# A change to a kernel

A Trainium2 kernel in raw Bass. Each change is traced through the code before it is run; then its result is given, and at the end why.

## The inputs

From the reference program:

~~~python
kernel_name = 'mk_conv_attn_hybrid_d4_conv_nchw96_3a7fa9'
~~~

The reference program's inputs, by name, type and shape:

~~~text
x: float32 [64, 96, 28, 28]
L0_conv_r_w1: float32 [24, 96]
L0_conv_r_b1: float32 [24]
L0_conv_r_w2: float32 [4, 24]
L0_conv_r_b2: float32 [4]
L0_conv_exp_w: float32 [576, 96]
L0_conv_bn1_g: float32 [576]
L0_conv_bn1_b: float32 [576]
L0_conv_bn1_m: float32 [576]
L0_conv_bn1_v: float32 [576]
L0_conv_dw_w: float32 [4, 576, 5, 5]
L0_conv_bn2_g: float32 [576]
L0_conv_bn2_b: float32 [576]
L0_conv_bn2_m: float32 [576]
L0_conv_bn2_v: float32 [576]
L0_conv_se_w1: float32 [24, 576]
L0_conv_se_b1: float32 [24]
L0_conv_se_w2: float32 [576, 24]
L0_conv_se_b2: float32 [576]
L0_conv_pw_w: float32 [4, 96, 576]
L0_conv_bn3_g: float32 [96]
L0_conv_bn3_b: float32 [96]
L0_conv_bn3_m: float32 [96]
L0_conv_bn3_v: float32 [96]
L1_conv_W_in: float32 [96, 384]
L1_conv_b_in: float32 [384]
L1_conv_w_dw: float32 [192, 1, 3, 3]
L1_conv_b_dw: float32 [192]
L1_conv_A_log: float32 [768, 16]
L1_conv_Dp: float32 [768]
L1_conv_W_x: float32 [768, 38]
L1_conv_W_delta: float32 [6, 768]
L1_conv_b_delta: float32 [768]
L1_conv_ln_g: float32 [192]
L1_conv_ln_b: float32 [192]
L1_conv_W_out: float32 [192, 96]
L2_attn_w1: float32 [192, 96]
L2_attn_bn1_gamma: float32 [192]
L2_attn_bn1_beta: float32 [192]
L2_attn_bn1_mean: float32 [192]
L2_attn_bn1_var: float32 [192]
L2_attn_r: float32 [192, 192]
L2_attn_i: float32 [192, 192]
L2_attn_rb: float32 [192]
L2_attn_ib: float32 [192]
L2_attn_w2: float32 [96, 192]
L2_attn_bn2_gamma: float32 [96]
L2_attn_bn2_beta: float32 [96]
L2_attn_bn2_mean: float32 [96]
L2_attn_bn2_var: float32 [96]
L2_ffn_W1: float32 [384, 96]
L2_ffn_b1: float32 [384]
L2_ffn_W2: float32 [96, 384]
L2_ffn_b2: float32 [96]
L3_attn_Wqkv: float32 [96, 288]
L3_attn_bqkv: float32 [288]
L3_attn_Wff: float32 [96, 96]
L3_attn_bff: float32 [96]
L3_ffn_W1: float32 [384, 96]
L3_ffn_b1: float32 [384]
L3_ffn_W2: float32 [96, 384]
L3_ffn_b2: float32 [96]
~~~

## The kernel

This version passes the check below. Parts that the changes do not touch are left out, as marked.

~~~python
import concourse.bass as bass
from concourse import mybir
from contextlib import ExitStack
F32 = mybir.dt.float32
F16 = mybir.dt.float16
F8 = mybir.dt.float8e5
ALU = mybir.AluOpType
ACT = mybir.ActivationFunctionType
C = 96
HW = 28
L = HW * HW
HALF = L // 2
E = 4
HID = 6 * C
T0 = 5
RHID = 24
TAPS = 25
CHUNK = 5
DRING = 2
D2 = 192
NS = 16
DR = 6
NK = 6
KS = (0, 1, 3, 4, 2, 5)
DECAYS = 3
PAIRS = 4
SLOTS = 2
UNITS = [(g, n, k) for g, ks in ((0, (0, 1, 3, 4)), (1, (2, 5))) for n in range(NS) for k in ks]
NU = len(UNITS)
HH = 192
FT = 99
FQ = 4
FN = FQ * FT
HFF = 384
SETUP_LINKS = 49
HEAD_LINKS = 11
MAIN_LINKS = 13
STATS_LINKS = 3
TAIL_LINKS = 6
DVE_LINKS = HEAD_LINKS + MAIN_LINKS + TAIL_LINKS
TK = 112
NT = L // TK
class Signal:
    def __init__(self, sem, per):
        self.sem, self.per = sem, per
    def at(self, i, count=None):
        return i * self.per + (self.per if count is None else count)
def later(i):
    return not (isinstance(i, int) and i == 0)
END = 1000
HEAD_AT = 0
CHUNK_AT = 3.50
CHUNK_HOP = 1.788
GATES_AT = 74.0
TAIL_AT = ((0, 0.0), (6, 11.5), (11, 16.4), (16, 21.5), (20, 35.0), (25, 39.7), (32, 46.5),
           (40, 54.4), (48, 64.8), (56, 74.2), (62, 78.1), (70, 85.0), (78, 91.6))
def tail_at(n):
    for (n0, at0), (n1, at1) in zip(TAIL_AT, TAIL_AT[1:]):
        if n <= n1:
            return at0 + (at1 - at0) * (n - n0) / (n1 - n0)
def chunk_at(q, h=0):
    return CHUNK_AT + CHUNK_HOP * (min(2 * q, q + 20) + h)
def go_on(steps, at):
    for s in steps:
        while s.at <= at:
            s.next()
class Beside:
    def __init__(self, steps):
        self.steps, self.at = steps, -END
        self.next()
    def next(self):
        self.at = next(self.steps, END + 1)
class Chain:
    def __init__(self, eng, sem, per):
        self.eng, self.sem, self.per, self.at, self.base = eng, sem, per, 0, 0
    def link(self, ins, alone=None):
        self.at += 1
        ins.then_inc(self.sem, 1)
        value = self.base + self.at
        self.eng.wait_ge(self.sem, value)
        if alone is not None:
            alone()
def build(nc, NB, A):
    ctx = ExitStack()
    with ctx:
        def sb(name, shape, dt=F32):
            return ctx.enter_context(nc.sbuf_tensor(name, shape, dt))
        def ps(name, cols):
            return ctx.enter_context(nc.psum_tensor(name, [128, cols], F32))
        def sig(name, per=1):
            return Signal(ctx.enter_context(nc.semaphore(name)), per)
        D = [ps("pair0", 1024), ps("pair1", 1024)]
        Y = ps("scan_sum", 1024)
        P = [ps("bank0", 512), ps("bank1", 512)]
        T = [D[0][:, 0:512], D[0][:, 512:1024]]
        X = [D[1][:, 0:512], D[1][:, 512:1024]]
        ident = sb("ident", [128, 128])
# ... lines 98 to 101 left out
        mean192 = sb("mean192", [128, 128])
        cosm = sb("cosm", [FT, FQ, FN])
        sinm = sb("sinm", [FT, FQ, FN])
        expT = sb("expT", [C, HID])
        dww = sb("dww", [128, E, T0 * TAPS])
        pww = sb("pww", [128, E, T0 * C])
        seT1 = sb("seT1", [128, T0, RHID])
        seT2 = sb("seT2", [RHID, T0, 128])
        rT1 = sb("rT1", [C, RHID])
        rT2 = sb("rT2", [RHID, E])
        rb1 = sb("rb1", [RHID, 1])
        rb2 = sb("rb2", [128, E])
        seb1 = sb("seb1", [RHID, 1])
        seb2 = sb("seb2", [128, T0])
        bn1 = sb("bn1", [128, 4, T0])
        bn2 = sb("bn2", [128, 4, T0])
        bn3 = sb("bn3", [C, 4, 1])
        rw = sb("rw", [128, NB, E])
        win = sb("win", [C, 4, 128])
        b_in = sb("b_in", [128, 4])
        w3 = sb("w3", [128, 2 * 9])
        b3 = sb("b3", [128, 2])
# ... lines 124 to 154 left out
        kern = sb("kern", [128, T0 * TAPS])
        pwm = sb("pwm", [128, T0 * C])
        wpw = pwm[:, :].rearrange("p (t c) -> p t c", t=T0)
        dg = sb("dg", [128, DRING, CHUNK, 128])
        pad = [sb(f"pad{b}", [128, 32, 32]) for b in range(2)]
        pad4 = sb("pad4", [128, 18, 32])
        dwo = sb("dwo", [128, 4, L])
        dwo4 = sb("dwo4", [128, HALF])
        rT2b = dwo[0:RHID, 0, 0:E * 128].rearrange("p (e n) -> p e n", e=E)
        ssum = sb("ssum", [128, 9])
        zse = sb("zse", [RHID, 1])
        scp = sb("scp", [128, T0])
        sc = sb("sc", [128, T0])
        x1 = sb("x1", [C, L])
        st = sb("st", [C, 2, 6])
# ... lines 170 to 184 left out
        t2 = sb("t2", [C, L])
# ... lines 186 to 199 left out
        bc_dram = nc.dram_tensor("bc_rows", [2 * NS, L], F32).ap()
# ... lines 201 to 203 left out
        rw_c = sig("rw_current")
        kern_r, pwm_r = sig("kernels_mixed"), sig("pointwise_mixed")
        diag_r, diag_u = sig("diagonals_built", 25), sig("diagonals_used", 20)
        exp_d, pad_r = sig("expanded", 9), sig("padded", 10)
        dw_d, dwo_r = sig("depthwise_summed", 9), sig("depthwise_out", 9)
        z_mm, z_r, sc_mm, sc_a, sc_r = sig("se_hidden_mm"), sig("se_hidden"), sig("se_gate_mm"), sig("se_gate_in"), sig("se_gate")
        wpw_r, pw_d, xb_r, x1_r = sig("pointwise_gated"), sig("pointwise_mm", 2), sig("x_biased"), sig("x1_ready", 2)
        g_pw, s_cpool = sig("group_power"), sig("constants_pool")
        x_left = sig("x_left")
        g_in, g_mm, g_ve, g_rs, xn1_r = sig("group_stats"), sig("group_mm"), sig("group_var"), sig("group_rstd"), sig("xn1_ready")
        win_mm, p3z, p3_r, c3_mm, xc_r = sig("in_proj", 2), sig("borders_zero"), sig("conv_in", 2), sig("conv3_mm"), sig("conv_out", 2)
        dbl_mm, dbl_r, bc_st = sig("dbl_mm"), sig("dbl_ready"), sig("bc_stored", 16)
        c3_v = sig("conv3_dve")
# ... lines 217 to 239 left out
        loads = []
        def param(dst, src):
            loads.append((dst, src))
        def bc(ap, p):
            return ap.partition_broadcast(p)
# ... lines 245 to 265 left out
            param(stageb[f], A[f"f{f}b1"])
            param(stagec[f], A[f"f{f}b2"])
        PARAMS = 16 * len(loads)
        xg = A["x"].rearrange("b c l -> c b l")
        PG = min(4, NB)
        pstage = [delta[0:C, 0:PG, :], du[0:C, 0:PG, :]]
        pooled = sb("pooled", [C, NB])
        hdn = xin[0:RHID, 0:NB]
        lg = w[4][:, 0:E * NB].rearrange("p (e b) -> p e b", e=E)
        le = w[3][:, 0:E * NB].rearrange("p (e b) -> p e b", e=E)
        lmax = w[2][:, 8:8 + NB]
        def u_of(k):
            t = xcB if k in (2, 5) else xcA
            return t[:, :] if k < 3 else t[:, ::-1]
        def last_unit(q):
            return max(j for j, (g, n, _) in enumerate(UNITS) if turn(g, n) == q)
        def turn(g, n):
            return g * NS + n
        def sample_of(t, i):
            return t[i, :, :] if isinstance(i, int) else t[bass.ds(i, 1), :, :].rearrange("b c l -> (b c) l")
        @block.sync
        def _(sp):
            for dst, src in loads:
                sp.dma_start(dst, src).then_inc(s_par.sem, 16)
            for b in range(NB // PG):
                if b >= 2:
                    sp.wait_ge(s_prepool.sem, b - 1)
                sp.dma_start(pstage[b % 2], xg[:, b * PG:(b + 1) * PG, :]).then_inc(s_pre[b % 2].sem, 16)
            def load_x(i):
                if later(i):
                    sp.wait_ge(x_left.sem, x_left.at(i, 0))
                sp.dma_start(xin[:, :], sample_of(A["x"], i)).then_inc(x_in.sem, 16)
            def rows(i):
                sp.wait_ge(dbl_r.sem, dbl_r.at(i))
                sp.dma_start(bc_dram, dbl[DR:DR + 2 * NS, :]).then_inc(bc_st.sem, 16)
                sp.wait_ge(bc_st.sem, bc_st.at(i))
                for q in range(2 * NS + 1):
                    if q < 2 * NS:
                        s, n = q % SLOTS, q % NS
                        if q >= SLOTS:
                            sp.wait_ge(drive_r.sem, drive_r.at(i, last_unit(q - SLOTS) + 1))
                        sp.dma_start(Bb[:, s, :], bc_dram[n, :].partition_broadcast(128)).then_inc(b_ld[s].sem, 16)
                    if q >= 1:
                        s, n = (q - 1) % SLOTS, (q - 1) % NS
                        if q - 1 >= SLOTS:
                            sp.wait_ge(prod_r.sem, prod_r.at(i, last_unit(q - 1 - SLOTS) + 1))
                        sp.dma_start(Cb[:, s, :], bc_dram[NS + n, :].partition_broadcast(128)).then_inc(c_ld[s].sem, 16)
            def store(i):
                sp.wait_ge(o_r.sem, o_r.at(i))
                sp.dma_start(sample_of(A["out"], i), t2[:, :]).then_inc(out_st.sem, 16)
            sp.wait_ge(s_prep.sem, 2)
            load_x(0)
            load_x(1)
            rows(0)
            with sp.Fori(1, NB - 1) as i:
                load_x(i + 1)
                rows(i)
                store(i - 1)
            rows(NB - 1)
            store(NB - 2)
            store(NB - 1)
            sp.wait_ge(out_st.sem, out_st.at(NB - 1))
        @block.tensor
        def _(pe):
            def alone(b=0):
                pe.matmul(T[b][0:1, 0:1], ident[:, 0:1], ident[:, 0:1], start=True, stop=True)
            def mm(out, lhsT, rhs, start=True, stop=True):
                return pe.matmul(out, lhsT, rhs, start=start, stop=stop)
            pe.wait_ge(s_setup.sem, 1)
            mm(P[0][0:RHID, 0:NB], rT1[:, :], pooled[:, :]).then_inc(s_prep.sem, 1)
            pe.wait_ge(s_prea.sem, 2)
            for e in range(E):
# ... lines 338 to 341 left out
            def expand_first(i):
                pe.wait_ge(x_in.sem, x_in.at(i))
                if later(i):
                    pe.wait_ge(p3_r.sem, p3_r.at(i - 1))
                for h in range(2):
                    mm(P[h][:, 0:HALF], expT[:, 0:128], xin[:, h * HALF:(h + 1) * HALF]).then_inc(exp_d.sem, 1)
            def expand(i, t):
                if t == 4:
                    pe.wait_ge(pad_r.sem, pad_r.at(i, 7))
                    mm(X[0][0:64, 0:448], expT[:, 512:576], xin[:, 0:448])
                    mm(X[0][64:128, 0:448], expT[:, 512:576], xin[:, L - 448:L]).then_inc(exp_d.sem, 1)
                    return
                if t == 1 and later(i):
                    pe.wait_ge(dl_c.sem, dl_c.at(i - 1))
                for h in range(2):
                    if t >= 2:
                        pe.wait_ge(pad_r.sem, pad_r.at(i, 2 * t - 1 + h))
                    mm(X[h][:, 0:HALF], expT[:, 128 * t:128 * t + 128], xin[:, h * HALF:(h + 1) * HALF]).then_inc(exp_d.sem, 1)
            def depthwise(i, t):
                for c in range(TAPS // CHUNK):
                    q = t * (TAPS // CHUNK) + c
                    for h in range(2 if t < 4 else 1):
                        yield chunk_at(q, h)
                        if h == 0:
                            pe.wait_ge(pad_r.sem, pad_r.at(i, 2 * t + 2 if t < 4 else 10))
                            pe.wait_ge(diag_r.sem, diag_r.at(i, q + 1))
                        if c == 0 and t >= 1:
                            pe.wait_ge(dwo_r.sem, dwo_r.at(i, 2 * t - 1 + h))
                        for a in range(CHUNK):
                            tap = c * CHUNK + a
                            dy, dx = tap // 5, tap % 5
                            src = (pad[t % 2][:, 14 * h + dy:14 * h + dy + 14, dx:dx + HW] if t < 4
                                   else pad4[:, dy:dy + 14, dx:dx + HW])
                            last = mm(P[h][:, 0:HALF], dg[:, q % DRING, a, :], src, start=tap == 0, stop=tap == TAPS - 1)
                        if c == TAPS // CHUNK - 1:
                            last.then_inc(dw_d.sem, 1)
                    if c < TAPS // CHUNK - 1:
                        last.then_inc(diag_u.sem, 1)
                    if c == 2 and t + 2 < T0:
                        yield chunk_at(q, 1) + 0.5
                        expand(i, t + 2)
            def head(i):
                yield HEAD_AT
                expand(i, 1)
                for t in range(T0):
                    yield from depthwise(i, t)
                yield chunk_at(25)
                pe.wait_ge(dwo_r.sem, dwo_r.at(i))
                for n in range(9):
                    last = mm(P[0][0:RHID, 0:1], seT1[:, n // 2, :], ssum[:, n:n + 1], start=n == 0, stop=n == 8)
                last.then_inc(z_mm.sem, 1)
                yield chunk_at(25) + 1
                pe.wait_ge(z_r.sem, z_r.at(i))
                for t in range(T0):
                    last = mm(P[1][:, t:t + 1], seT2[:, t, :], zse[:, :])
                last.then_inc(sc_mm.sem, 1)
                yield chunk_at(25) + 3.5
                pe.wait_ge(wpw_r.sem, wpw_r.at(i))
                for h in range(2):
                    for t in range(4):
                        mm(P[h][0:C, 0:HALF], wpw[:, t, :], dwo[:, t, h * HALF:(h + 1) * HALF], start=t == 0, stop=False)
                    mm(P[h][0:C, 0:HALF], wpw[64 * h:64 * h + 64, 4, :], dwo4[64 * h:64 * h + 64, :], start=False).then_inc(pw_d.sem, 1)
            def pair(out, lhsT, rhs, start=True, stop=True, rows=128):
                for h in range(2):
                    last = mm(out[0:rows, 512 * h:512 * h + HALF], lhsT, rhs(h), start=start, stop=stop)
                return last
            def halves(t):
                return lambda h: t[:, h * HALF:(h + 1) * HALF]
            def stats(i):
                pe.wait_ge(g_in.sem, g_in.at(i))
                mm(P[0][0:C, 0:2], group[:, :], gst[:, 0:2]).then_inc(g_mm.sem, 1)
            def project(i):
                pe.wait_ge(xn1_r.sem, xn1_r.at(i))
                if later(i):
                    pe.wait_ge(ln1_l.sem, ln1_l.at(i, 0))
                pair(D[1], win[:, 0, :], halves(xn1)).then_inc(win_mm.sem, 1)
                for h in range(2):
                    last = mm(P[h][:, 0:HALF], win[:, 1, :], xn1[:, h * HALF:(h + 1) * HALF])
                last.then_inc(win_mm.sem, 1)
            def pre(i, ahead):
                pe.wait_ge(p3_r.sem, p3_r.at(i, 2))
                src = pad3[1].rearrange("p (y x) -> p y x", x=30)
# ... lines 424 to 439 left out
                for m, k in enumerate(KS):
                    if m >= 2:
                        pe.wait_ge(dl_c.sem, dl_c.at(i, m - 1))
                    pair(D[m % 2], wdl[:, k, :], lambda h: dbl[0:DR, h * HALF:(h + 1) * HALF]).then_inc(dl_mm.sem, 1)
            def scan(i, *between):
                for j, (g, n, k) in enumerate(UNITS):
                    if j % 4 == 3:
# ... lines 447 to 452 left out
                        wgt, rows = (ident[:, :], 128) if g == 0 else (fold[:, :], 64)
                        pair(Y, wgt, halves(prod[:, (j // 2 - 1) % PAIRS, :]), start=first, stop=final, rows=rows).then_inc(summed.sem, 1)
                    go_on(between, j + 4.75)
                go_on(between, END)
            def gates(i, ahead):
                for b, rows in enumerate((128, 64)):
                    yield GATES_AT + 2 * b
                    if b == 0 and ahead:
                        pe.wait_ge(pad_r.sem, pad_r.at(i + 1))
                    elif b == 0:
                        pe.wait_ge(dl_c.sem, dl_c.at(i))
                    else:
                        pe.wait_ge(sz_r.sem, sz_r.at(i, 1))
                    pair(D[1], win[:, 2 + b, 0:rows], halves(xn1), rows=rows).then_inc(z_mm1.sem, 1)
            def post(i, ahead):
                if later(i):
                    pe.wait_ge(o_16.sem, o_16.at(i, 0))
                pe.wait_ge(yB_r.sem, yB_r.at(i))
                pair(D[0], mean192[:, :], halves(yA), stop=False)
                pair(D[0], mean192[0:64, :], halves(yB), start=False).then_inc(m1_mm.sem, 1)
                if ahead:
                    stats(i + 1)
                pe.wait_ge(sq1_r.sem, sq1_r.at(i))
                pe.wait_ge(sz_r.sem, sz_r.at(i))
                pair(D[1], mean192[:, :], halves(sqA), stop=False)
                pair(D[1], mean192[0:64, :], halves(sqB), start=False).then_inc(v1_mm.sem, 1)
                if ahead:
                    project(i + 1)
                pe.wait_ge(yn_r.sem, yn_r.at(i, 1))
                pair(D[0], wout[:, 0, :], halves(yA), stop=False, rows=C)
                pe.wait_ge(yn_r.sem, yn_r.at(i))
                pair(D[0], wout[0:64, 1, :], halves(yB), start=False, rows=C).then_inc(o1_mm.sem, 1)
            def norm(i, at, n, read, counts):
                yield tail_at(at)
                for h in range(2):
                    pe.wait_ge(read.sem, read.at(i, counts[h]))
                    mm(T[h][0:C, 0:HALF], mean96[:, :], t2[:, h * HALF:(h + 1) * HALF]).then_inc(lm.sem, 1)
                yield tail_at(at + 3)
                for h in range(2):
                    pe.wait_ge(lq.sem, lq.at(i, 2 * n + h + 1))
                    mm(T[h][0:C, 0:HALF], mean96[:, :], w[1][0:C, h * HALF:(h + 1) * HALF]).then_inc(lv.sem, 1)
# ... lines 494 to 555 left out
            def attention(i):
# ... lines 557 to 571 left out
                for n, (lhsT, rhs, rows, cols) in enumerate(steps):
                    yield tail_at(52 + 2 * n)
                    pe.wait_ge(sm_r.sem, sm_r.at(i, n + 1))
                    mm(T[(n + 1) % 2][0:rows, 0:cols], lhsT[:, :], rhs[:, :]).then_inc(sm_mm.sem, 1)
                yield tail_at(60)
                pe.wait_ge(sm_r.sem, sm_r.at(i, 5))
                for h in (1, 0):
                    mm(T[h][0:C, 0:HALF], zz[:, :], xa[:, h * HALF:(h + 1) * HALF]).then_inc(a_mm.sem, 1)
            def tail(i, scanned=None):
                yield from mixer(i, scanned)
                yield from ffn(i, 0, 26)
                yield from attention(i)
                yield from ffn(i, 1, 62)
            def sample(i, ahead, *between):
                pre(i, ahead)
                scan(i, *between, Beside(gates(i, ahead)))
                post(i, ahead)
# ... lines 589 to 597 left out
        def two(t, rows=128):
            return t.rearrange("p (h c) -> p h c", h=2)
        def banks(t, rows=128):
            return t[0:rows, :].rearrange("p (h c) -> p h c", h=2)[:, :, 0:HALF]
        @block.scalar
        def _(act):
            chain = Chain(act, act_s.sem, 1)
            def ac(out, in_, f, bias=0.0, scale=1.0, **more):
                return act.activation(out, in_, f, bias=bias, scale=scale, **more)
            act.wait_ge(s_par.sem, PARAMS)
# ... lines 608 to 614 left out
            act.wait_ge(s_prep.sem, 1)
            ac(hdn, P[0][0:RHID, 0:NB], ACT.Relu, bias=rb1[:, :], scale=1.0 / L).then_inc(s_prea.sem, 1)
            act.wait_ge(s_setup.sem, 2)
            ac(le, lg, ACT.Exp).then_inc(s_prea.sem, 1)
            def padded(i, t):
                if t < 4:
                    for h in range(2):
                        act.wait_ge(exp_d.sem, exp_d.at(i, 2 * t + h + 1))
                        if t >= 2:
                            act.wait_ge(dw_d.sem, dw_d.at(i, 2 * (t - 1)))
                        ac(pad[t % 2][:, 2 + 14 * h:16 + 14 * h, 2:30], (P if t == 0 else X)[h][:, 0:HALF].rearrange("p (y x) -> p y x", x=HW), ACT.Silu,
                           bias=bn1[:, 1, t:t + 1], scale=bn1[:, 0, t:t + 1]).then_inc(pad_r.sem, 1)
                else:
                    act.wait_ge(exp_d.sem, exp_d.at(i, 9))
                    for h in range(2):
                        q = slice(64 * h, 64 * h + 64)
                        ac(pad4[q, 2 - 2 * h:18 - 2 * h, 2:30], X[0][q, 0:448].rearrange("p (y x) -> p y x", x=HW), ACT.Silu,
                           bias=bn1[q, 1, 4:5], scale=bn1[q, 0, 4:5]).then_inc(pad_r.sem, 1)
            def head(i):
                yield HEAD_AT + 0.6
                padded(i, 1)
                for t in range(T0):
                    for h in range(2 if t < 4 else 1):
                        yield chunk_at(5 * t + 4, h) + 0.9
                        act.wait_ge(dw_d.sem, dw_d.at(i, 2 * t + h + 1))
                        out = dwo[:, t, h * HALF:(h + 1) * HALF] if t < 4 else dwo4[:, :]
                        ac(out, P[h][:, 0:HALF], ACT.Silu, bias=bn2[:, 1, t:t + 1], scale=bn2[:, 0, t:t + 1],
                           accum_out=ssum[:, 2 * t + h:2 * t + h + 1]).then_inc(dwo_r.sem, 1)
                    if t + 2 < T0:
                        yield chunk_at(5 * t + 4, 1) + 1.4
                        padded(i, t + 2)
                yield chunk_at(25) + 0.6
                act.wait_ge(z_mm.sem, z_mm.at(i))
                ac(zse[:, :], P[0][0:RHID, 0:1], ACT.Silu, bias=seb1[:, :], scale=1.0 / L).then_inc(z_r.sem, 1)
                yield chunk_at(25) + 2.2
                act.wait_ge(sc_a.sem, sc_a.at(i))
                ac(sc[:, :], scp[:, :], ACT.Sigmoid).then_inc(sc_r.sem, 1)
                ac(xin[:, :], xin[:, :], ACT.Identity, bias=bn3[:, 1, :]).then_inc(xb_r.sem, 1)
            def padded3(i):
                for b, src in enumerate(([D[1][:, 0:512], D[1][:, 512:1024]], P)):
                    act.wait_ge(win_mm.sem, win_mm.at(i, b + 1))
                    act.wait_ge(p3z.sem, p3z.at(i))
                    dst = pad3[b].rearrange("p (y x) -> p y x", x=30)
                    for h in range(2):
                        last = ac(dst[:, 1 + 14 * h:15 + 14 * h, 1:29], src[h][:, 0:HALF].rearrange("p (y x) -> p y x", x=HW),
                                  ACT.Identity, bias=b_in[:, b:b + 1])
                    last.then_inc(p3_r.sem, 1)
            def pre(i, ahead):
                act.wait_ge(c3_v.sem, c3_v.at(i))
                ac(xcA[:, :], xcA[:, :], ACT.Silu, bias=b3[:, 0:1]).then_inc(xc_r.sem, 1)
                act.wait_ge(c3_mm.sem, c3_mm.at(i))
                ac(two(xcB[:, :]), banks(D[1]), ACT.Silu, bias=b3[:, 1:2]).then_inc(xc_r.sem, 1)
                act.wait_ge(dbl_mm.sem, dbl_mm.at(i))
                ac(two(dbl[:, :]), banks(D[0], DR + 2 * NS), ACT.Copy).then_inc(dbl_r.sem, 1)
                if ahead:
                    padded(i + 1, 0)
                softplus(i, 0, 4)
            def softplus(i, first, end):
                for m in range(first, end):
                    act.wait_ge(dl_c.sem, dl_c.at(i, m + 1))
                    ac(du[:, KS[m], :], delta[:, KS[m], :], ACT.Abs).then_inc(dl_a.sem, 1)
                for m in range(first, end):
                    act.wait_ge(dl_a.sem, dl_a.at(i, m + 1))
                    ac(du[:, KS[m], :], du[:, KS[m], :], ACT.Exp, scale=-1.0).then_inc(dl_e.sem, 1)
                for m in range(first, end):
                    act.wait_ge(dl_e.sem, dl_e.at(i, m + 1))
                    ac(du[:, KS[m], :], du[:, KS[m], :], ACT.Ln, bias=eps[:, 3:4]).then_inc(dl_l.sem, 1)
            def scan(i, *between):
                for j, (g, n, k) in enumerate(UNITS):
                    go_on(between, j - 3)
                    if j == 6:
                        softplus(i, 4, NK)
                    if n == 0:
                        act.wait_ge(dl_r.sem, dl_r.at(i, KS.index(k) + 1))
                    if j >= DECAYS:
                        act.wait_ge(state_r.sem, state_r.at(i, j - DECAYS + 1))
                    ac(decay[:, j % DECAYS, :], delta[:, k, :], ACT.Exp, scale=alog[:, k, n:n + 1]).then_inc(decay_r.sem, 1)
                go_on(between, END)
            def gates(i):
                for b, (t, rows) in enumerate(((szA, 128), (szB, 64))):
                    yield GATES_AT + 2 * b + 0.6
                    act.wait_ge(z_mm1.sem, z_mm1.at(i, b + 1))
                    act.wait_ge(decay_r.sem, decay_r.at(i, 64))
                    ac(two(t), banks(D[1], rows), ACT.Silu, bias=b_in[0:rows, 2 + b:3 + b]).then_inc(sz_r.sem, 1)
            def post(i, ahead):
                for b, (y, q) in enumerate(((yA, sqA), (yB, sqB))):
                    act.wait_ge(yc_r.sem, yc_r.at(i, b + 1))
                    ac(q, y, ACT.Square).then_inc(sq1_r.sem, 1)
                act.wait_ge(v1_mm.sem, v1_mm.at(i))
                ac(two(r192), banks(D[1]), ACT.Ln, bias=eps[:, 1:2]).then_inc(ln1_l.sem, 1)
                act.wait_ge(ln1_l.sem, ln1_l.at(i))
                ac(r192, r192, ACT.Exp, scale=-0.5).then_inc(r1_r.sem, 1)
                if ahead:
                    padded3(i + 1)
            def norm(i, at, n):
# ... lines 710 to 715 left out
                for h in range(2):
                    act.wait_ge(lv.sem, lv.at(i, 2 * n + h + 1))
                    ac(w[1][0:C, cols[h]], T[h][0:C, 0:HALF], ACT.Ln, bias=eps[0:C, 1:2]).then_inc(ll.sem, 1)
                for h in range(2):
                    act.wait_ge(ll.sem, ll.at(i, 2 * n + h + 1))
                    ac(w[1][0:C, cols[h]], w[1][0:C, cols[h]], ACT.Exp, scale=-0.5).then_inc(lr.sem, 1)
            def mixer(i):
                yield from norm(i, 0, 0)
# ... lines 724 to 743 left out
            def ffn(i, f, at):
                yield from norm(i, at, 1 + 2 * f)
                for m in range(3):
                    yield tail_at(at + 7 + 2 * m)
                    for h in range(2):
                        q = 6 * f + 2 * m + h + 1
                        act.wait_ge(h_mm.sem, h_mm.at(i, q))
                        ac(h16[:, m, h * HALF:(h + 1) * HALF], T[h][:, 0:HALF], ACT.Copy).then_inc(h_16.sem, 1)
                yield tail_at(at + 14)
                for h in range(2):
                    act.wait_ge(o_mm.sem, o_mm.at(i, 2 * f + h + 1))
                    ac(o16[:, h * HALF:(h + 1) * HALF], T[h][0:C, 0:HALF], ACT.Copy).then_inc(o_16.sem, 1)
            def attention(i):
                yield from norm(i, 42, 2)
                yield tail_at(49)
                for b, (t0, t1) in enumerate(((0, 4), (4, 7))):
                    act.wait_ge(tr_mm.sem, tr_mm.at(i, b + 1))
                    src = T[b][0:TK, 0:(t1 - t0) * TK].rearrange("p (t c) -> p t c", c=TK)[:, :, 0:C + 1]
                    ac(xt[:, t0:t1, :], src, ACT.Copy).then_inc(tr_r.sem, 1)
            def tail(i):
                yield from mixer(i)
                yield from ffn(i, 0, 26)
                yield from attention(i)
                yield from ffn(i, 1, 62)
            def sample(i, ahead, *between):
                pre(i, ahead)
                scan(i, *between, Beside(gates(i)))
                post(i, ahead)
# ... lines 772 to 783 left out
            def alone():
                ticks[0] = ticks[0] % 30 + 1
                v.tensor_copy(tick_v[0:1, ticks[0]:ticks[0] + 1], eps[0:1, 0:1])
            link = chain.link
            def tt(out, a, b, op):
                return v.tensor_tensor(out, a, b, op)
            def wide(t, q):
                return t[:, :].unsqueeze(1).to_broadcast([FT, q, HH])
# ... lines 792 to 818 left out
            def fold_norm(t, rows):
                link(v.reciprocal(t[0:rows, 3, :], t[0:rows, 3, :]))
                link(tt(t[0:rows, 0, :], t[0:rows, 0, :], t[0:rows, 3, :], ALU.mult))
                link(tt(t[0:rows, 2, :], t[0:rows, 2, :], t[0:rows, 0, :], ALU.mult))
                link(tt(t[0:rows, 1, :], t[0:rows, 1, :], t[0:rows, 2, :], ALU.subtract))
# ... lines 824 to 857 left out
            def head(i):
                yield HEAD_AT + 4
                link(v.tensor_scalar(pwm[:, :], pww[:, 0, :], rwc[:, 0:1], None, ALU.mult))
                for e in range(1, E):
                    link(v.scalar_tensor_tensor(pwm[:, :], pww[:, e, :], rwc[:, e:e + 1], pwm[:, :], ALU.mult, ALU.add))
                yield chunk_at(25) + 1.7
                v.wait_ge(sc_mm.sem, sc_mm.at(i))
                tt(scp[:, :], P[1][:, 0:T0], seb2[:, :], ALU.add).then_inc(sc_a.sem, 1)
                yield chunk_at(25) + 2.9
                v.wait_ge(sc_r.sem, sc_r.at(i))
                tt(wpw[:, :, :], pwm[:, :].rearrange("p (t c) -> p t c", t=T0), sc[:, :].unsqueeze(2).to_broadcast([128, T0, C]),
                   ALU.mult).then_inc(wpw_r.sem, 1)
                yield chunk_at(25) + 4.2
                v.wait_ge(xb_r.sem, xb_r.at(i))
                for h in range(2):
                    v.wait_ge(pw_d.sem, pw_d.at(i, h + 1))
                    cols = slice(h * HALF, (h + 1) * HALF)
                    v.scalar_tensor_tensor(xin[:, cols], P[h][0:C, 0:HALF], bn3[:, 0, :], xin[:, cols], ALU.mult, ALU.add).then_inc(x1_r.sem, 1)
                for h in range(2):
                    v.wait_ge(x1_r.sem, x1_r.at(i, h + 1))
                    last = v.bn_stats(st[:, h, :], xin[:, h * HALF:(h + 1) * HALF])
                link(last, alone)
                link(v.bn_aggr(gst[:, 4:6], st[:, :, :].rearrange("p a b -> p (a b)")))
                link(v.tensor_copy(gst[:, 0:1], gst[:, 4:5]))
                v.scalar_tensor_tensor(gst[:, 1:2], gst[:, 4:5], gst[:, 4:5], gst[:, 5:6], ALU.mult, ALU.add).then_inc(g_in.sem, 1)
            def stats(i):
                v.wait_ge(g_mm.sem, g_mm.at(i))
                v.tensor_copy(gst[:, 2:4], P[0][0:C, 0:2]).then_inc(g_ve.sem, 1)
                v.wait_ge(g_ve.sem, g_ve.at(i))
                link(tt(gst[:, 6:7], gst[:, 2:3], gst[:, 2:3], ALU.mult))
                link(tt(gst[:, 6:7], gst[:, 3:4], gst[:, 6:7], ALU.subtract))
                v.tensor_scalar(gst[:, 6:7], gst[:, 6:7], 1e-5, None, ALU.add).then_inc(g_rs.sem, 1)
                v.wait_ge(g_pw.sem, g_pw.at(i))
                link(v.scalar_tensor_tensor(gst[:, 7:8], gst[:, 2:3], -1.0, gst[:, 6:7], ALU.mult, ALU.mult))
                v.tensor_scalar(xn1[:, :], xin[:, :], gst[:, 6:7], gst[:, 7:8], ALU.mult, ALU.add).then_inc(xn1_r.sem, 1)
# ... lines 893 to 912 left out
            def steps(i, first, end):
                for m in range(first, end):
                    v.wait_ge(dl_l.sem, dl_l.at(i, m + 1))
                    v.scalar_tensor_tensor(delta[:, KS[m], :], delta[:, KS[m], :], 0.0, du[:, KS[m], :], ALU.max, ALU.add).then_inc(dl_r.sem, 1)
                    v.wait_ge(xc_r.sem, xc_r.at(i))
                    v.wait_ge(dl_r.sem, dl_r.at(i, m + 1))
                    tt(du[:, KS[m], :], delta[:, KS[m], :], u_of(KS[m]), ALU.mult).then_inc(du_r.sem, 1)
# ... lines 920 to 935 left out
                def add_pair(p):
                    other = prod[:, PAIRS, ::-1] if UNITS[2 * p][0] == 1 else prod[:, PAIRS, :]
                    v.wait_ge(prod_r.sem, prod_r.at(i, 2 * p + 2))
                    tt(prod[:, p % PAIRS, :], prod[:, p % PAIRS, :], other, ALU.add).then_inc(paired.sem, 1)
# ... lines 940 to 976 left out
            def norm(i, at, n, out, **more):
                yield tail_at(at + 1)
                for h in range(2):
                    cols = slice(h * HALF, (h + 1) * HALF)
                    v.wait_ge(lm.sem, lm.at(i, 2 * n + h + 1))
                    tt(w[0][0:C, cols], t2[:, cols], T[h][0:C, 0:HALF], ALU.subtract).then_inc(lc.sem, 1)
                yield tail_at(at + 5)
                v.wait_ge(lr.sem, lr.at(i, 2 * n + 2))
                v.wait_ge(lc.sem, lc.at(i, 2 * n + 2))
                alone()
                v.tensor_tensor(out, w[0][0:C, :], w[1][0:C, :], ALU.mult, **more).then_inc(ln_r.sem, 1)
# ... lines 988 to 1072 left out
            def f4(n):
                return w[n][0:FT, 0:FQ * HH].rearrange("p (q c) -> p q c", q=FQ)
            def fl(n):
                return w[n][0:FT, 0:FQ * HH]
            def tail(i):
                yield from mixer(i)
                yield tail_at(26)
                v.wait_ge(t3_r.sem, t3_r.at(i))
                yield from ffn(i, 0, 26)
                yield from attention(i)
                yield tail_at(62)
                v.wait_ge(a_r.sem, a_r.at(i))
                yield from ffn(i, 1, 62)
            def sample(i, links, ahead, *between):
                chain.at = 0
                pre(i, ahead)
                scan(i, *between)
                post(i, ahead)
                assert chain.at == links, chain.at
# ... lines 1092 to 1105 left out
        def _(pool):
            def diagonals(out, values, n):
                return pool.affine_select(out=out, in_=values.unsqueeze(2).to_broadcast([128, n, 128]), compare_op=ALU.is_equal,
                                          fill=0.0, base=0, pattern=[[0, n], [-1, 128]], channel_multiplier=1)
            ticks = [0]
            def alone():
                ticks[0] = ticks[0] % 30 + 1
                pool.tensor_tensor(tick_p[0:1, ticks[0]:ticks[0] + 1], eps[0:1, 0:1], eps[0:1, 0:1], ALU.mult)
# ... lines 1114 to 1118 left out
            def head(i):
                for q in range(T0 * TAPS // CHUNK):
                    yield chunk_at(q) - 2.5 if q >= 2 else -END
                    if q == 0:
                        pool.wait_ge(kern_r.sem, kern_r.at(i))
                        if later(i):
                            pool.wait_ge(dw_d.sem, dw_d.at(i, 0))
                            alone()
                    if q >= DRING:
                        t, c = (q - DRING) // 5, (q - DRING) % 5
                        if c < 4:
                            pool.wait_ge(diag_u.sem, diag_u.at(i, 4 * t + c + 1))
                            alone()
                        else:
                            pool.wait_ge(dw_d.sem, dw_d.at(i, 2 * t + 2))
                            alone()
                    diagonals(dg[:, q % DRING, :, :], kern[:, q * CHUNK:(q + 1) * CHUNK], CHUNK).then_inc(diag_r.sem, 1)
            def stats(i):
                pool.wait_ge(g_rs.sem, g_rs.at(i))
                pool.tensor_tensor(gst[:, 6:7], gst[:, 6:7], eps[0:C, 2:3], ALU.pow).then_inc(g_pw.sem, 1)
            def pre(i):
                if later(i):
                    pool.wait_ge(summed.sem, summed.at(i, 0))
                if later(i):
                    pool.wait_ge(yB_r.sem, yB_r.at(i, 0))
                    alone()
                pool.memset(pad3[0], 0.0)
                pool.memset(pad3[1], 0.0).then_inc(p3z.sem, 1)
# ... lines 1147 to 1160 left out
            def quad(i, q):
                pool.wait_ge(paired.sem, paired.at(i, 2 * q + 2))
                total, other = prod[:, 2 * q % PAIRS, :], (2 * q + 1) % PAIRS
                pool.tensor_tensor(total, total, prod[:, other, ::-1] if UNITS[4 * q][0] == 0 else prod[:, other, :], ALU.add).then_inc(
                    quad_r.sem, 1)
            def sample(i, *between):
                pre(i)
                scan(i, *between)
# ... lines 1169 to 1176 left out
def lay_out(p, NB):
    import numpy as np
    f = {k: np.asarray(v) for k, v in p.items()}
    a = {}
    a["x"] = f["x"].reshape(NB, C, L)
    ch = np.array([[128 * t + p if t < 4 else 512 + p % 64 for t in range(5)] for p in range(128)])
    bn = lambda n: np.stack([f[n + "_" + s] for s in ("g", "b", "m", "v")])
    a["expT"] = f["L0_conv_exp_w"].T
    a["dww"] = f["L0_conv_dw_w"].reshape(4, 576, 25)[:, ch].transpose(1, 0, 2, 3).reshape(128, 4, 125)
    a["pww"] = f["L0_conv_pw_w"][:, :, ch].transpose(2, 0, 3, 1).reshape(128, 4, 480)
    a["seT1"] = f["L0_conv_se_w1"][:, ch].transpose(1, 2, 0)
    a["seT2"] = f["L0_conv_se_w2"][ch].transpose(2, 1, 0)
    a["rT1"], a["rT2"] = f["L0_conv_r_w1"].T, f["L0_conv_r_w2"].T
    a["rb1"], a["rb2"] = f["L0_conv_r_b1"][:, None], f["L0_conv_r_b2"]
    a["seb1"], a["seb2"] = f["L0_conv_se_b1"][:, None], f["L0_conv_se_b2"][ch]
    a["bn1"], a["bn2"] = (bn(n)[:, ch].transpose(1, 0, 2) for n in ("L0_conv_bn1", "L0_conv_bn2"))
    a["bn3"] = bn("L0_conv_bn3").T[:, :, None]
    two = np.array([[q, 128 + q % 64] for q in range(128)])
    inner = np.concatenate([two, 192 + two], 1)
    a["win"], a["b_in"] = f["L1_conv_W_in"][:, inner].transpose(0, 2, 1), f["L1_conv_b_in"][inner]
    a["w3"], a["b3"] = f["L1_conv_w_dw"].reshape(192, 9)[two].reshape(128, 18), f["L1_conv_b_dw"][two]
    q = np.arange(128)
    base = np.stack([q, 192 + q, np.where(q < 64, 128 + q, 320 + q - 64)], 1)
    rows = np.concatenate([base, 384 + base], 1)
# ... lines 1201 to 1233 left out
def kernel(**inputs):
    import numpy as np
    import concourse.bacc as bacc
    from concourse.bass_utils import run_bass_kernel_spmd
    n_samples = np.asarray(inputs["x"]).shape[0]
    nc = bacc.Bacc("TRN2", target_bir_lowering=False, num_devices=1)
    arrays = {f"in_{name}": a for name, a in lay_out(inputs, n_samples).items()}
    args = {name[3:]: nc.dram_tensor(name, a.shape, F32, kind="ExternalInput").ap() for name, a in arrays.items()}
    args["out"] = nc.dram_tensor("out_dram", (n_samples, C, L), F32, kind="ExternalOutput").ap()
    build(nc, n_samples, args)
    r = run_bass_kernel_spmd(nc, [arrays], core_ids=[0])
    return np.asarray(r.results[0]["out_dram"]).reshape(n_samples, C, HW, HW)
~~~

## The check

Each version is built for the chip and then run in the instruction-level simulator with its race detector on. The run must end, and the outputs must be finite and agree with the reference within bounds. A version can fail by a data race, a semaphore race, a deadlock, NaN or inf, wrong values, a read of memory that it has not written, or a refusal by the build. The simulator fills memory that was never written with NaN and refuses most reads of bytes that still belong to an earlier tile. The race detector takes semaphore waits and drains, with what follows from them, as order. Queue order serves between TensorE's matmuls and transposes, except in the row-tile case below; on another engine it does not order a compute instruction's write after an earlier compute instruction's read, whatever the distance. It also counts as data races, when nothing orders them, two engines on one PSUM bank and 32-partition quadrant, reads included; two matmuls from different row tiles of one tiling mode into one bank and quadrant; and two Pool instructions in which different Q7 cores both read or both write the same 16 partitions, the cores being counted from each operand's start partition. A wait on an engine's compute instruction covers its earlier compute instructions. Most reads of SBUF or PSUM bytes last written under another tensor's name are refused, padding included.

## Change 1, to the kernel above

~~~diff
--- before.py
+++ after.py
@@ -13,6 +13,7 @@
 E = 4
 HID = 6 * C
 T0 = 5
+M0 = 9
 RHID = 24
 TAPS = 25
 CHUNK = 5
@@ -52,6 +53,7 @@
 CHUNK_AT = 3.50
 CHUNK_HOP = 1.788
 GATES_AT = 74.0
+CROSS_TURN = 30
 TAIL_AT = ((0, 0.0), (6, 11.5), (11, 16.4), (16, 21.5), (20, 35.0), (25, 39.7), (32, 46.5),
            (40, 54.4), (48, 64.8), (56, 74.2), (62, 78.1), (70, 85.0), (78, 91.6))
 def tail_at(n):
@@ -105,7 +107,7 @@
         expT = sb("expT", [C, HID])
         dww = sb("dww", [128, E, T0 * TAPS])
         pww = sb("pww", [128, E, T0 * C])
-        seT1 = sb("seT1", [128, T0, RHID])
+        seT1 = sb("seT1", [128, M0, RHID])
         seT2 = sb("seT2", [RHID, T0, 128])
         rT1 = sb("rT1", [C, RHID])
         rT2 = sb("rT2", [RHID, E])
@@ -114,7 +116,7 @@
         seb1 = sb("seb1", [RHID, 1])
         seb2 = sb("seb2", [128, T0])
         bn1 = sb("bn1", [128, 4, T0])
-        bn2 = sb("bn2", [128, 4, T0])
+        bn2 = sb("bn2", [128, 4, M0])
         bn3 = sb("bn3", [C, 4, 1])
         rw = sb("rw", [128, NB, E])
         win = sb("win", [C, 4, 128])
@@ -158,9 +160,9 @@
         dg = sb("dg", [128, DRING, CHUNK, 128])
         pad = [sb(f"pad{b}", [128, 32, 32]) for b in range(2)]
         pad4 = sb("pad4", [128, 18, 32])
-        dwo = sb("dwo", [128, 4, L])
-        dwo4 = sb("dwo4", [128, HALF])
-        rT2b = dwo[0:RHID, 0, 0:E * 128].rearrange("p (e n) -> p e n", e=E)
+        crossed = sb("crossed", [128, T0 - 1, C])
+        dwo = sb("dwo", [128, M0, HALF])
+        rT2b = dwo[0:RHID, 0:2, :].rearrange("p m l -> p (m l)")[:, 0:E * 128].rearrange("p (e n) -> p e n", e=E)
         ssum = sb("ssum", [128, 9])
         zse = sb("zse", [RHID, 1])
         scp = sb("scp", [128, T0])
@@ -207,6 +209,7 @@
         exp_d, pad_r = sig("expanded", 9), sig("padded", 10)
         dw_d, dwo_r = sig("depthwise_summed", 9), sig("depthwise_out", 9)
         z_mm, z_r, sc_mm, sc_a, sc_r = sig("se_hidden_mm"), sig("se_hidden"), sig("se_gate_mm"), sig("se_gate_in"), sig("se_gate")
+        cross_r = sig("pointwise_crossed", 32)
         wpw_r, pw_d, xb_r, x1_r = sig("pointwise_gated"), sig("pointwise_mm", 2), sig("x_biased"), sig("x1_ready", 2)
         g_pw, s_cpool = sig("group_power"), sig("constants_pool")
         x_left = sig("x_left")
@@ -269,7 +272,7 @@
         xg = A["x"].rearrange("b c l -> c b l")
         PG = min(4, NB)
         pstage = [delta[0:C, 0:PG, :], du[0:C, 0:PG, :]]
-        pooled = sb("pooled", [C, NB])
+        pooled = t2[:, 0:NB]
         hdn = xin[0:RHID, 0:NB]
         lg = w[4][:, 0:E * NB].rearrange("p (e b) -> p e b", e=E)
         le = w[3][:, 0:E * NB].rearrange("p (e b) -> p e b", e=E)
@@ -295,11 +298,17 @@
                 if later(i):
                     sp.wait_ge(x_left.sem, x_left.at(i, 0))
                 sp.dma_start(xin[:, :], sample_of(A["x"], i)).then_inc(x_in.sem, 16)
-            def rows(i):
+            def cross(i):
+                sp.wait_ge(wpw_r.sem, wpw_r.at(i))
+                for h in range(2):
+                    sp.dma_start(crossed[64 * h:64 * h + 64, :, :], wpw[64 - 64 * h:128 - 64 * h, 0:T0 - 1, :]).then_inc(cross_r.sem, 16)
+            def rows(i, ahead):
                 sp.wait_ge(dbl_r.sem, dbl_r.at(i))
                 sp.dma_start(bc_dram, dbl[DR:DR + 2 * NS, :]).then_inc(bc_st.sem, 16)
                 sp.wait_ge(bc_st.sem, bc_st.at(i))
                 for q in range(2 * NS + 1):
+                    if q == CROSS_TURN and ahead:
+                        cross(i + 1)
                     if q < 2 * NS:
                         s, n = q % SLOTS, q % NS
                         if q >= SLOTS:
@@ -316,12 +325,13 @@
             sp.wait_ge(s_prep.sem, 2)
             load_x(0)
             load_x(1)
-            rows(0)
+            cross(0)
+            rows(0, True)
             with sp.Fori(1, NB - 1) as i:
                 load_x(i + 1)
-                rows(i)
+                rows(i, True)
                 store(i - 1)
-            rows(NB - 1)
+            rows(NB - 1, False)
             store(NB - 2)
             store(NB - 1)
             sp.wait_ge(out_st.sem, out_st.at(NB - 1))
@@ -360,26 +370,42 @@
             def depthwise(i, t):
                 for c in range(TAPS // CHUNK):
                     q = t * (TAPS // CHUNK) + c
-                    for h in range(2 if t < 4 else 1):
-                        yield chunk_at(q, h)
-                        if h == 0:
+                    for part in range(2 if t < 4 else 1):
+                        yield chunk_at(q, part)
+                        if part == 0:
                             pe.wait_ge(pad_r.sem, pad_r.at(i, 2 * t + 2 if t < 4 else 10))
                             pe.wait_ge(diag_r.sem, diag_r.at(i, q + 1))
-                        if c == 0 and t >= 1:
-                            pe.wait_ge(dwo_r.sem, dwo_r.at(i, 2 * t - 1 + h))
-                        for a in range(CHUNK):
+                            if c == 0 and t >= 1:
+                                pe.wait_ge(dwo_r.sem, dwo_r.at(i, 2 * t))
+                            beside()
+                        for a in ((0, 1), (2, 3, 4))[part] if t < 4 else range(CHUNK):
                             tap = c * CHUNK + a
                             dy, dx = tap // 5, tap % 5
-                            src = (pad[t % 2][:, 14 * h + dy:14 * h + dy + 14, dx:dx + HW] if t < 4
-                                   else pad4[:, dy:dy + 14, dx:dx + HW])
-                            last = mm(P[h][:, 0:HALF], dg[:, q % DRING, a, :], src, start=tap == 0, stop=tap == TAPS - 1)
-                        if c == TAPS // CHUNK - 1:
-                            last.then_inc(dw_d.sem, 1)
+                            if t < 4:
+                                last = quarters(tap, dg[:, q % DRING, a, :],
+                                                lambda j: pad[t % 2][:, 14 * j + dy:14 * j + dy + 14, dx:dx + HW])
+                            else:
+                                last = [mm(P[0][:, 0:HALF], dg[:, q % DRING, a, :], pad4[:, dy:dy + 14, dx:dx + HW],
+                                           start=tap == 0, stop=tap == TAPS - 1)]
                     if c < TAPS // CHUNK - 1:
-                        last.then_inc(diag_u.sem, 1)
+                        last[-1].then_inc(diag_u.sem, 1)
+                    else:
+                        for final in last:
+                            final.then_inc(dw_d.sem, 1)
                     if c == 2 and t + 2 < T0:
                         yield chunk_at(q, 1) + 0.5
                         expand(i, t + 2)
+            def beside():
+                pe.matmul(P[0][0:1, 511:512], ident[:, 0:1], ident[:, 0:1], start=False, stop=True, skip_group_check=True)
+            def quarters(tap, weights, src):
+                last = []
+                for g in range(2):
+                    rows = slice(64 * g, 64 * g + 64)
+                    for j in range(2):
+                        ins = mm(P[g][64 * j:64 * j + 64, 0:HALF], weights[rows, rows], src(j)[rows],
+                                 start=tap == 0, stop=tap == TAPS - 1)
+                    last.append(ins)
+                return last
             def head(i):
                 yield HEAD_AT
                 expand(i, 1)
@@ -388,7 +414,7 @@
                 yield chunk_at(25)
                 pe.wait_ge(dwo_r.sem, dwo_r.at(i))
                 for n in range(9):
-                    last = mm(P[0][0:RHID, 0:1], seT1[:, n // 2, :], ssum[:, n:n + 1], start=n == 0, stop=n == 8)
+                    last = mm(P[0][0:RHID, 0:1], seT1[:, n, :], ssum[:, n:n + 1], start=n == 0, stop=n == 8)
                 last.then_inc(z_mm.sem, 1)
                 yield chunk_at(25) + 1
                 pe.wait_ge(z_r.sem, z_r.at(i))
@@ -397,10 +423,15 @@
                 last.then_inc(sc_mm.sem, 1)
                 yield chunk_at(25) + 3.5
                 pe.wait_ge(wpw_r.sem, wpw_r.at(i))
-                for h in range(2):
-                    for t in range(4):
-                        mm(P[h][0:C, 0:HALF], wpw[:, t, :], dwo[:, t, h * HALF:(h + 1) * HALF], start=t == 0, stop=False)
-                    mm(P[h][0:C, 0:HALF], wpw[64 * h:64 * h + 64, 4, :], dwo4[64 * h:64 * h + 64, :], start=False).then_inc(pw_d.sem, 1)
+                pe.wait_ge(cross_r.sem, cross_r.at(i))
+                beside()
+                for m in range(M0):
+                    for h in range(2):
+                        rows = slice(64 * h, 64 * h + 64)
+                        weights = wpw if m % 2 == h or m == M0 - 1 else crossed
+                        last = mm(P[h][0:C, 0:HALF], weights[rows, m // 2, :], dwo[rows, m, :], start=m == 0, stop=m == M0 - 1)
+                        if m == M0 - 1:
+                            last.then_inc(pw_d.sem, 1)
             def pair(out, lhsT, rhs, start=True, stop=True, rows=128):
                 for h in range(2):
                     last = mm(out[0:rows, 512 * h:512 * h + HALF], lhsT, rhs(h), start=start, stop=stop)
@@ -637,9 +668,9 @@
                     for h in range(2 if t < 4 else 1):
                         yield chunk_at(5 * t + 4, h) + 0.9
                         act.wait_ge(dw_d.sem, dw_d.at(i, 2 * t + h + 1))
-                        out = dwo[:, t, h * HALF:(h + 1) * HALF] if t < 4 else dwo4[:, :]
-                        ac(out, P[h][:, 0:HALF], ACT.Silu, bias=bn2[:, 1, t:t + 1], scale=bn2[:, 0, t:t + 1],
-                           accum_out=ssum[:, 2 * t + h:2 * t + h + 1]).then_inc(dwo_r.sem, 1)
+                        m = 2 * t + h
+                        ac(dwo[:, m, :], P[h][:, 0:HALF], ACT.Silu, bias=bn2[:, 1, m:m + 1], scale=bn2[:, 0, m:m + 1],
+                           accum_out=ssum[:, m:m + 1]).then_inc(dwo_r.sem, 1)
                     if t + 2 < T0:
                         yield chunk_at(5 * t + 4, 1) + 1.4
                         padded(i, t + 2)
@@ -1180,16 +1211,17 @@
     a = {}
     a["x"] = f["x"].reshape(NB, C, L)
     ch = np.array([[128 * t + p if t < 4 else 512 + p % 64 for t in range(5)] for p in range(128)])
+    split = np.array([[64 * m + p % 64 for m in range(9)] for p in range(128)])
     bn = lambda n: np.stack([f[n + "_" + s] for s in ("g", "b", "m", "v")])
     a["expT"] = f["L0_conv_exp_w"].T
     a["dww"] = f["L0_conv_dw_w"].reshape(4, 576, 25)[:, ch].transpose(1, 0, 2, 3).reshape(128, 4, 125)
     a["pww"] = f["L0_conv_pw_w"][:, :, ch].transpose(2, 0, 3, 1).reshape(128, 4, 480)
-    a["seT1"] = f["L0_conv_se_w1"][:, ch].transpose(1, 2, 0)
+    a["seT1"] = f["L0_conv_se_w1"][:, split].transpose(1, 2, 0)
     a["seT2"] = f["L0_conv_se_w2"][ch].transpose(2, 1, 0)
     a["rT1"], a["rT2"] = f["L0_conv_r_w1"].T, f["L0_conv_r_w2"].T
     a["rb1"], a["rb2"] = f["L0_conv_r_b1"][:, None], f["L0_conv_r_b2"]
     a["seb1"], a["seb2"] = f["L0_conv_se_b1"][:, None], f["L0_conv_se_b2"][ch]
-    a["bn1"], a["bn2"] = (bn(n)[:, ch].transpose(1, 0, 2) for n in ("L0_conv_bn1", "L0_conv_bn2"))
+    a["bn1"], a["bn2"] = bn("L0_conv_bn1")[:, ch].transpose(1, 0, 2), bn("L0_conv_bn2")[:, split].transpose(1, 0, 2)
     a["bn3"] = bn("L0_conv_bn3").T[:, :, None]
     two = np.array([[q, 128 + q % 64] for q in range(128)])
     inner = np.concatenate([two, 192 + two], 1)
~~~

### Trace

1. The hunks in order:
   - `M0 = 9` and `CROSS_TURN = 30` are added.
   - `seT1` grows to 9 blocks and `bn2` to 9 columns.
   - `crossed` [128, 4, 96] is new. `dwo` becomes [128, 9, 392] and absorbs `dwo4`. `rT2b` is re-cut from `dwo`.
   - Semaphore `cross_r` is new, with 32 per sample.
   - `pooled` becomes `t2[:, 0:NB]`.
   - The sync queue gets `cross(i)`: `cross(0)` stands before `rows(0, True)`, and `cross(i + 1)` stands inside `rows` at q == 30.
   - TensorE depthwise for t < 4 becomes four 64x64 matmuls per tap into banks P[0] and P[1]. `beside()` writes P[0] column 511.
   - The squeeze matmul uses `seT1[:, n, :]`. The pointwise matmuls use `wpw` or `crossed`, with K=64.
   - ScalarE writes `dwo[:, m, :]`. `lay_out` gets `split`.

2. Sizes. Old `dwo` plus `dwo4` is 3136 + 392 = 3528 floats, and the new one is 9 * 392 = 3528. `crossed` adds 1536 bytes, `seT1` 384 and `bn2` 64. These additions come to about 2 KiB, and the total cannot be formed from the printed lines. `rT2b` takes 512 of the 784 contiguous floats of two blocks, which fits.

3. Depthwise layout. With g=1, j=0 the matmul is `P[1][0:64, 0:392]`, with `weights[64:128, 64:128]` and the pad rows of partitions 64..127, spatial half 0. So P[g] holds channels 128t+64g+(p%64), with the half chosen by p//64. `split` gives 64m + p%64 with m = 2t+g, which agrees for `bn2` and `seT1`. At t=4 the full matmul with `pad4` gives channels 512+p%64 in m=8, which also agrees.

4. Do two row tiles meet in one bank? Row tile 0 writes only P[0] and row tile 64 writes only P[1]. The pair j=0 and j=1 are column tiles of one row tile on disjoint quadrants. The Trainium skill's PSUM page lets different column tiles use one bank on disjoint partitions; what it reports as colliding between TensorE writes is different row tiles of one tiling mode in one bank and quadrant. For P[1], the row-tile-64 writes follow `expand_first` through `pad_r`. The later K=24 gate matmul follows them through the `dwo_r` and `z_r` waits. The pointwise group again puts row tile h into P[h] only. No conflict appears.

5. Does `beside()` collide with a reader of P[0]? At t=0, `pad_r` count 2 covers ScalarE's reads of P. At t≥1, c=0, the wait `dwo_r.at(i, 2 * t)` covers both of the previous reads. Before the pointwise group, `z_r` and `wpw_r` cover the reads of P[0] and P[1]. With start=False it touches only column 511. The bank's written bits were cleared by the preceding start=True matmul, so it overwrites first and adds afterwards, and nobody reads that column.

6. Depthwise counts. `dw_d` gets two increments per t < 4 (the last instruction of g=0 and of g=1) and one at t=4, nine in all. `last[-1]` for `diag_u` is the final matmul of the chunk. In part 0 of chunk 4, `last` is reassigned in part 1 before the increments. These agree with `sig(..., 9)` and `sig(..., 20)`.

7. Pointwise weights. `wpw[0:64, t]` holds block 2t and `wpw[64:128, t]` holds block 2t+1. For h=0, m=1, `crossed[0:64, 0]` was copied from `wpw[64:128, 0]`, which is block 1. For h=1, m=2, `crossed[64:128, 1]` comes from `wpw[0:64, 1]`, which is block 2. For m=8 both halves of `wpw[:, 4]` hold block 8. The values are right.

8. Ordering of `crossed`. The copy follows `wpw_r`. TensorE waits for the full 32(i+1), two DMAs of 16 each, which the DMA page requires (only the full count says that the data landed). DVE's next write of `pwm` follows `pw_d`, which follows `cross_r`. The next copy into `crossed` follows `wpw_r` of i+1, which follows `sc_mm` of i+1, behind the old pointwise matmuls.

9. Order on the sync queue at the start: `sp.wait_ge(s_prep.sem, 2)`, `load_x(0)`, `load_x(1)`, `cross(0)`, `rows(0, True)`. `load_x(1)` has `later(1)` true and waits for `x_left.at(1, 0)` = 1. What does the count 1 stand for? The increment is left out. The DMA behind that wait overwrites the single buffer `xin`, though, so in the passing kernel count 1 must come after sample 0's last use of `xin`. Those uses include `v.scalar_tensor_tensor(xin[:, cols], P[h][0:C, 0:HALF], ..., xin[:, cols], ...)` and the `xn1` computation. A count reached earlier would already have been a race.

10. Who releases that use? DVE waits `pw_d.at(0, h + 1)` first. TensorE issues the matmuls that increment `pw_d` only after `pe.wait_ge(cross_r.sem, cross_r.at(0))`, which is 32. `cross_r` is incremented only by the DMAs of `cross`, and all of these, those of `cross(0)` first, stand behind `load_x(1)` on the same queue. The cycle is: sync waits for `x_left` ≥ 1, which needs DVE past `pw_d` ≥ 1, which needs TensorE past `cross_r` ≥ 32, which needs sync past `load_x(1)`. Before the change TensorE waited only for `wpw_r`, which DVE supplies without anything that stands behind `load_x(1)` on the sync queue, so there was no cycle.

11. Could another increment of `cross_r` break it? The printed additions show none; `cross` is its only producer. `x_left` is not touched by the diff. The cycle therefore does not depend on timing.

12. The later placements. In iteration i, `load_x(i + 1)` waits for sample i's `x_left`, and `cross(i)` was issued in `rows(i - 1, ...)`, so the start-up cycle does not recur. At q == 30 the sync queue has passed waits on `drive_r` 88 (`last_unit(27)` = 87) and `prod_r` 86. TensorE reaches the pointwise step at chunk_at(25)+3.5 = 87.46, after unit 83. Whether DVE's products reach 86 before its step at 88.16 depends on scan lines left out. The run does not get that far.

13. `pooled` in `t2`: its writer is in the left-out setup, through the same Python name, and `t2` is otherwise used in the later tail. No fault is visible here.

14. Weighing. Layout, bank use and counts hold up in the printed lines. The start-up cycle among the sync queue, TensorE and DVE is certain on every schedule. It stops sample 0 at its pointwise matmuls, and no earlier fault was found. The forecast is a deadlock.

Verdict before the run: it deadlocks (chance of passing: 4 in 100).

### Result

The version deadlocked.

~~~text
DeadlockException: Deadlock detected!
simulate(): machine quiescent with 55 timeline(s) still parked — deadlock:
  core 0 I-1179: parked on SemWait { wait: SyncWait { sync_type: semaphore, id: 123, ant_name: Some("pointwise_crossed"), wait_mode: sem_ge_imm, wait_value: Some(32), wait_reg: None }, receive_overhead_ns: 29 }
  core 0 I-139: parked on SemWait { wait: SyncWait { sync_type: semaphore, id: 130, ant_name: Some("x_left"), wait_mode: sem_ge_imm, wait_value: Some(1), wait_reg: None }, receive_overhead_ns: 0 }
  core 0 I-3643: parked on SemWait { wait: SyncWait { sync_type: semaphore, id: 136, ant_name: Some("in_proj"), wait_mode: sem_ge_imm, wait_value: Some(1), wait_reg: None }, receive_overhead_ns: 4 }
[cut]
~~~

## Trying a fix

Step 10 already found this cycle. `I-1179` is TensorE's `cross_r` wait for 32 (`pointwise_crossed`), and `I-139` is the sync queue in `load_x(1)` on `x_left` for 1. `I-3643`, `in_proj` for 1, likely waits downstream of them. The list is cut at `[cut]`.

~~~diff
--- before.py
+++ after.py
@@ -325,6 +325,6 @@
             sp.wait_ge(s_prep.sem, 2)
             load_x(0)
+            cross(0)
             load_x(1)
-            cross(0)
             rows(0, True)
             with sp.Fori(1, NB - 1) as i:
~~~

`cross(0)` needs only `wpw_r` of sample 0, which rests on `load_x(0)` and the setup, so it now supplies 32 before the queue waits for `x_left`. Counts and space are unchanged. Later samples get their copy one `rows` call ahead. The remaining risk is `CROSS_TURN`: `drive_r` 88 and `prod_r` 86, for which the queue waits first, must not need work behind DVE's `pw_d` wait or TensorE's `cross_r` wait, which rests on left-out scan lines and looks likely. Races hidden by the early stop weigh less. Chance of passing: 82 in 100.

The patched version passed the check.

The run confirms the move of `cross(0)` and, in the simulator, the kept `CROSS_TURN`; the patched version was not run on a chip. The patch cures the fault and gives up no part of the change. The forecast's "supplies 32 before the queue waits" is inexact: `cross(0)` only issues the two DMAs by then, and their increments may land later. Its remark on `CROSS_TURN` guessed at left-out scan lines, as it said.

## Why change 1 failed

The rule comes from the code: a wait blocks everything behind it on its queue. The Trainium skill's hang guide lists an unsatisfiable set of semaphore waits as a cause of hangs. Before the change, TensorE's pointwise step waited only for `wpw_r`, so nothing that `load_x(1)` waited for stood behind it on the sync queue. A chip would stall in the same way on every schedule (not run).

The trace in hindsight. The forecast was right, and by the real cause. Steps 9 and 10 decided it, and both hold. Recounted: 1536 + 384 + 64 = 1984 bytes; `last_unit(27)` = 87 and `last_unit(26)` + 1 = 86; `chunk_at(25)` = 83.96, which gives 87.46 and 88.16.

Step 9 inferred the meaning of `x_left` from the overwrite of `xin`, because its increment is left out. The message supports that inference. Step 12 left a doubt on unseen scan lines, `cross(i + 1)` at turn 30, and step 13 rested on unseen setup lines for `pooled` inside `t2`. The patched version keeps both and passes, which settles them for the simulator only.

To carry over. When a DMA that another engine now waits for is added to a queue, list the waits ahead of it on that queue, the start-up calls before the loop included, and check that none needs work that comes after the new wait.
